# Pre-layernorm graph layer: adjacency product, projection, ReLU and residual add

A Trainium2 kernel in raw Bass, and a series of changes to it. Each change is traced through the code, then its result is given.

The kernel walks 192 steps over packed blocks of `adj`. `sync` loads `raw`, `scalar` copies it to `high`, `vector` subtracts to give `low`, and `tensor` multiplies `high` by both parts of the split normalised input, `h_high` and `h_low`, and `low` by `h_high`, into PSUM banks. In the first group the layernorm statistics are computed in batches beside these steps: `vector` makes means and variances, `scalar` the squares and the ReLU, and `gpsimd` the power and the normalisation. While a later group of column blocks accumulates, the finished banks are drained, projected by `W`, passed through bias and ReLU, added to `x` and stored. All ordering between engines comes from counted semaphores, with ring slots for `raw`, `high`, `low`, `x_sb` and `z_sb`.

## The reference

~~~python
import numpy as np
import jax
import jax.numpy as jnp
def _softmax(x, axis=-1):
    return jax.nn.softmax(x, axis=axis)
def _gelu(x):
    return jax.nn.gelu(x, approximate=True)
def _silu(x):
    return jax.nn.silu(x)
def _sigmoid(x):
    return jax.nn.sigmoid(x)
def _layernorm(x, axis=-1, eps=1e-05):
    m = jnp.mean(x, axis=axis, keepdims=True)
    v = jnp.var(x, axis=axis, keepdims=True)
    return (x - m) / jnp.sqrt(v + eps)
def _scatter_add(tgt, idx, src, axis=0):
    return tgt.at[idx].add(src)
def _segment_sum(src, seg, n):
    return jax.ops.segment_sum(src, seg, n)
kernel_name = 'mk_adj_preln_d1_adj_r2_4ea8b2'
def setup_inputs(seed: int=0):
    np.random.seed(seed)
    _w = jnp.asarray
    def _rec_inputs():
        import jax
        import jax.numpy as jnp
        _gk = jax.random.key(seed)
        x = -0.0002928 + 1 * jax.random.normal(jax.random.fold_in(_gk, 1), (8192, 128), jnp.float32)
        _w = (1.0 + jnp.arange(8192, dtype=jnp.float32)) ** (-0.5)
        _w = _w / _w.mean()
        _pij = jnp.clip(0.000488281 * _w[:, None] * _w[None, :], 0.0, 1.0)
        _a = jax.random.uniform(jax.random.fold_in(_gk, 2), (8192, 8192)) < _pij
        _a = jnp.logical_or(_a, jnp.eye(8192, dtype=bool))
        _af = _a.astype(jnp.float32)
        _af = _af * jax.random.uniform(jax.random.fold_in(_gk, 3), (8192, 8192), jnp.float32, 0.05, 1)
        adj = _af
        return (x, adj)
    x, adj = _rec_inputs()
    def _L0_gnn_setup():
        import jax, jax.numpy as jnp
        import numpy as np
        N, D_IN, D_OUT = (8192, 128, 128)
        key = jax.random.key(seed)
        k1, k2, k3, k4 = jax.random.split(key, 4)
        x = jax.random.normal(k1, (N, D_IN), dtype=jnp.float32)
        adj = jax.random.uniform(k2, (N, N), dtype=jnp.float32)
        W = jax.random.normal(k3, (D_IN, D_OUT), dtype=jnp.float32) / np.sqrt(D_IN)
        b = jax.random.normal(k4, (D_OUT,), dtype=jnp.float32) * 0.01
        return {'x': x, 'adj': adj, 'W': W, 'b': b}
    _L0_gnn_all = _L0_gnn_setup()
    _L0_gnn_in = {k: v for k, v in _L0_gnn_all.items() if k in ('W', 'b')}
    del _L0_gnn_all
    return {'x': x, 'adj': adj, 'L0_gnn_W': _L0_gnn_in['W'], 'L0_gnn_b': _L0_gnn_in['b']}
def reference(x, adj, L0_gnn_W, L0_gnn_b):
    import jax
    import jax.numpy as jnp
    def _L0_gnn_ref(x, adj, W, b):
        import jax, jax.numpy as jnp
        import numpy as np
        N, D_IN, D_OUT = (8192, 128, 128)
        support = jnp.matmul(x, W)
        out = jnp.matmul(adj, support) + b
        return jax.nn.relu(out)
    h = jnp.maximum(_layernorm(x, axis=-1), 0.0)
    x = x + _L0_gnn_ref(h, adj, L0_gnn_W, L0_gnn_b)
    return x
_drawn_inputs = setup_inputs
def setup_inputs(seed=0):
    import zlib
    import numpy as np
    out = dict(_drawn_inputs(seed))
    spreads = {}
    factors = {'L0_gnn_b': 8.0}
    for name, (base, spread) in spreads.items():
        noise = np.random.default_rng([zlib.crc32(name.encode()), seed]).standard_normal(out[name].shape)
        drawn = base * np.exp(spread * noise) if base else spread * noise
        out[name] = jnp.asarray(drawn.astype(out[name].dtype))
    for name, factor in factors.items():
        out[name] = (out[name] * factor).astype(out[name].dtype)
    return out
~~~

## The kernel

This version passes the check below.

~~~python
from contextlib import ExitStack
import concourse.bass as bass
from concourse import mybir
P = 128
BANK = 512
N = 8192
TILES = N // P
COL_BLOCKS = N // BANK
PSUM_BANKS = 8
WIDTHS = [6, 2, 6, 2]
DEPTHS = [1, 2, 1, 2]
FIRST_BLOCK = [0, 6, 8, 14]
FIRST_BANK = [0, 6, 0, 6]
STEPS = [TILES // d for d in DEPTHS]
FIRST_STEP = [sum(STEPS[:g]) for g in range(len(WIDTHS))]
ALL_STEPS = sum(STEPS)
LAST = ALL_STEPS - 1
RAW_SLOTS, HIGH_SLOTS, LOW_SLOTS = 4, 3, 2
WIDEST = max(w * d for w, d in zip(WIDTHS, DEPTHS)) * BANK
OPENING = [1, 1, 2, 2]
BATCHES = [(0, 1), (1, 4)] + [(t, t + 4) for t in range(4, TILES, 4)]
X_SLOTS = 4
Z_SLOTS = 2
DRAIN_AT, DRAIN_EVERY = 3, 4
PROJECT_AFTER, RELU_AFTER, STORE_AFTER = 1, 5, 10
OUT_SLOTS = 2
EPS = 1e-5
ALU = mybir.AluOpType
ACT = mybir.ActivationFunctionType
AXIS = mybir.AxisListType
F32 = mybir.dt.float32
F32R = mybir.dt.float32r
def group_of(t):
    return max(g for g in range(len(WIDTHS)) if FIRST_STEP[g] <= t)
def x_slot(j):
    return max(j - 1, 0) % X_SLOTS
def drained_at(t, after):
    for g in range(len(WIDTHS) - 1):
        for c in range(WIDTHS[g]):
            if FIRST_STEP[g + 1] + DRAIN_AT + c * DRAIN_EVERY + after == t:
                return FIRST_BLOCK[g] + c
    return None
def bank_of(n):
    g = max(g for g in range(len(WIDTHS)) if FIRST_BLOCK[g] <= n)
    return FIRST_BANK[g] + n - FIRST_BLOCK[g]
def gnn_layer(nc, x_rows, x_blocks, adj_groups, W, b, out_blocks):
    with ExitStack() as ctx:
        def sb(name, shape, dt=F32):
            return ctx.enter_context(nc.sbuf_tensor(name, shape, dt))
        def sem(name):
            return ctx.enter_context(nc.semaphore(name))
        raw = sb("raw", [P, RAW_SLOTS, WIDEST])
        high = sb("high", [P, HIGH_SLOTS, WIDEST], F32R)
        low = sb("low", [P, LOW_SLOTS, WIDEST], F32R)
        h_high = sb("h_high", [P, TILES, P], F32R)
        h_low = sb("h_low", [P, TILES, P], F32R)
        x_sb = sb("x_sb", [P, X_SLOTS, BANK])
        z_sb = sb("z_sb", [P, Z_SLOTS, BANK])
        squares = sb("squares", [P, 4, P])
        neg_sum = sb("neg_sum", [P, TILES])
        neg_mean = sb("neg_mean", [P, TILES])
        sum_squares = sb("sum_squares", [P, TILES])
        var_eps = sb("var_eps", [P, TILES])
        minus_half = sb("minus_half", [P, TILES])
        rstd = sb("rstd", [P, TILES])
        W_sb = sb("W_sb", [P, P])
        W_high = sb("W_high", [P, P], F32R)
        W_low = sb("W_low", [P, P], F32R)
        bias = sb("bias", [P, 1])
        sum_high = sb("sum_high", [P, OUT_SLOTS, BANK], F32R)
        sum_low = sb("sum_low", [P, OUT_SLOTS, BANK], F32R)
        relu_out = sb("relu_out", [P, OUT_SLOTS, BANK])
        banks = ctx.enter_context(nc.psum_tensor("banks", [P, PSUM_BANKS, BANK], F32))
        raw_landed = [sem(f"raw_landed{s}") for s in range(RAW_SLOTS)]
        opening_landed = [sem(f"opening_landed{i}") for i in range(len(OPENING))]
        closing_landed = [sem(f"closing_landed{c}") for c in range(WIDTHS[-1])]
        x_landed = [sem(f"x_landed{s}") for s in range(X_SLOTS)]
        x_first_landed = sem("x_first_landed")
        res_landed = [sem(f"res_landed{s}") for s in range(X_SLOTS)]
        params_landed = sem("params_landed")
        constants_ready = sem("constants_ready")
        summed = sem("summed")
        mean_ready = sem("mean_ready")
        squared = sem("squared")
        var_ready = sem("var_ready")
        rstd_ready = sem("rstd_ready")
        z_ready = sem("z_ready")
        h_high_ready = sem("h_high_ready")
        h_low_ready = sem("h_low_ready")
        W_high_ready = sem("W_high_ready")
        W_low_ready = sem("W_low_ready")
        opening_high = sem("opening_high")
        opening_low = sem("opening_low")
        closing_high = sem("closing_high")
        closing_low = sem("closing_low")
        high_ready = sem("high_ready")
        low_ready = sem("low_ready")
        high_used = sem("high_used")
        products_done = sem("products_done")
        closing_products = sem("closing_products")
        sum_high_ready = sem("sum_high_ready")
        sum_low_ready = sem("sum_low_ready")
        projected = sem("projected")
        relu_ready = sem("relu_ready")
        output_ready = sem("output_ready")
        stored = [sem(f"stored{s}") for s in range(X_SLOTS)]
        block = ctx.enter_context(nc.Block())
        def columns(t):
            g = group_of(t)
            return WIDTHS[g] * DEPTHS[g] * BANK
        def landed(t):
            return 16 * len([s for s in range(1, t + 1) if s % RAW_SLOTS == t % RAW_SLOTS])
        def x_landed_count(j):
            return 16 * len([i for i in range(1, j + 1) if x_slot(i) == x_slot(j)])
        def tiles_before(j):
            return BATCHES[j][0]
        @block.sync
        def _(sp):
            def load_x(j):
                if j > X_SLOTS:
                    sp.wait_ge(z_ready, BATCHES[j - X_SLOTS][1])
                first, end = BATCHES[j]
                at = first % 4
                into = x_sb[:, x_slot(j), at * P:(at + end - first) * P]
                sp.dma_start(into, x_rows[:, first * P:end * P]) \
                  .then_inc(x_first_landed if j == 0 else x_landed[x_slot(j)], 16)
            def load_residual(n):
                if n < X_SLOTS:
                    sp.wait_ge(z_ready, TILES)
                else:
                    sp.wait_ge(stored[n % X_SLOTS], 16 * (n // X_SLOTS))
                sp.dma_start(x_sb[:, n % X_SLOTS, :], x_blocks[n]).then_inc(res_landed[n % X_SLOTS], 16)
            def store(n):
                sp.wait_ge(output_ready, n + 1)
                sp.dma_start(out_blocks[n], x_sb[:, n % X_SLOTS, :]).then_inc(stored[n % X_SLOTS], 16)
            load_x(0)
            start = 0
            for i, width in enumerate(OPENING):
                cols = slice(start * BANK, (start + width) * BANK)
                sp.dma_start(raw[:, 0, cols], adj_groups[0][0][:, cols]).then_inc(opening_landed[i], 16)
                start += width
                if i == 0:
                    load_x(1)
                if i == 1:
                    load_x(2)
            sp.dma_start(W_sb[:, :], W).then_inc(params_landed, 16)
            sp.dma_start(bias[:, :], b).then_inc(params_landed, 16)
            for t in range(1, ALL_STEPS):
                g = group_of(t)
                s = t - FIRST_STEP[g]
                if g == 0 and s % 4 == 1 and s // 4 + 3 < len(BATCHES):
                    load_x(s // 4 + 3)
                if t >= RAW_SLOTS:
                    sp.wait_ge(low_ready, t - RAW_SLOTS + 1)
                if t == LAST:
                    half = columns(t) // WIDTHS[g]
                    for c in range(WIDTHS[g]):
                        cols = slice(c * half, (c + 1) * half)
                        sp.dma_start(raw[:, t % RAW_SLOTS, cols], adj_groups[g][s][:, cols]) \
                          .then_inc(closing_landed[c], 16)
                else:
                    sp.dma_start(raw[:, t % RAW_SLOTS, 0:columns(t)], adj_groups[g][s]) \
                      .then_inc(raw_landed[t % RAW_SLOTS], 16)
                n = drained_at(t, 0)
                if n is not None:
                    load_residual(n)
                n = drained_at(t, STORE_AFTER)
                if n is not None:
                    store(n)
            for t in range(ALL_STEPS, ALL_STEPS + STORE_AFTER):
                n = drained_at(t, STORE_AFTER)
                if n is not None:
                    store(n)
            for n in range(FIRST_BLOCK[-1], COL_BLOCKS):
                load_residual(n)
            for n in range(FIRST_BLOCK[-1], COL_BLOCKS):
                store(n)
            for s in range(X_SLOTS):
                sp.wait_ge(stored[s], 16 * (COL_BLOCKS // X_SLOTS))
        @block.gpsimd
        def _(pool):
            nc.gpsimd.memset(minus_half[:, :], -0.5).then_inc(constants_ready, 1)
            pool.wait_ge(constants_ready, 1)
            for j, (first, end) in enumerate(BATCHES):
                pool.wait_ge(var_ready, j + 1)
                nc.gpsimd.tensor_tensor(rstd[:, first:end], var_eps[:, first:end],
                                        minus_half[:, first:end], ALU.pow).then_inc(rstd_ready, 1)
                pool.wait_ge(rstd_ready, j + 1)
                if j >= 3:
                    pool.wait_ge(h_low_ready, BATCHES[j - Z_SLOTS][1])
                for t in range(first, end):
                    cols = slice(t % 4 * P, t % 4 * P + P)
                    nc.gpsimd.tensor_scalar(z_sb[:, x_slot(j) % Z_SLOTS, cols],
                                            x_sb[:, x_slot(j), cols],
                                            neg_mean[:, t:t + 1], rstd[:, t:t + 1],
                                            ALU.add, ALU.mult).then_inc(z_ready, 1)
        @block.scalar
        def _(act):
            def square(j, tiles):
                act.wait_ge(mean_ready, j + 1)
                for t in tiles:
                    cols = slice(t % 4 * P, t % 4 * P + P)
                    if t >= 4:
                        act.wait_ge(squared, t - 3)
                    nc.scalar.activation(squares[:, t % 4, :], x_sb[:, x_slot(j), cols], ACT.Square,
                                         bias=neg_mean[:, t:t + 1],
                                         accum_out=sum_squares[:, t:t + 1]).then_inc(squared, 1)
            def rectify(j):
                first, end = BATCHES[j]
                act.wait_ge(z_ready, end)
                at = first % 4
                nc.scalar.activation(h_high[:, first:end, :],
                                     z_sb[:, x_slot(j) % Z_SLOTS, at * P:(at + end - first) * P]
                                     .rearrange("p (t d) -> p t d", d=P),
                                     ACT.Relu).then_inc(h_high_ready, 1)
            def opening(i):
                start = sum(OPENING[:i])
                cols = slice(start * BANK, (start + OPENING[i]) * BANK)
                act.wait_ge(opening_landed[i], 16)
                nc.scalar.activation(high[:, 0, cols], raw[:, 0, cols], ACT.Copy).then_inc(opening_high, 1)
            def sum_to_high(n):
                if n >= OUT_SLOTS:
                    act.wait_ge(projected, n - OUT_SLOTS + 1)
                nc.scalar.activation(sum_high[:, n % OUT_SLOTS, :], banks[:, bank_of(n), :],
                                     ACT.Copy).then_inc(sum_high_ready, 1)
            def relu(n):
                act.wait_ge(projected, n + 1)
                if n >= OUT_SLOTS:
                    act.wait_ge(output_ready, n - OUT_SLOTS + 1)
                nc.scalar.activation(relu_out[:, n % OUT_SLOTS, :], banks[:, bank_of(n), :], ACT.Relu,
                                     bias=bias[:, 0:1]).then_inc(relu_ready, 1)
            square(0, range(0, 1))
            opening(0)
            rectify(0)
            opening(1)
            square(1, range(1, 4))
            opening(2)
            rectify(1)
            opening(3)
            act.wait_ge(params_landed, 32)
            nc.scalar.activation(W_high[:, :], W_sb[:, :], ACT.Copy).then_inc(W_high_ready, 1)
            for t in range(1, ALL_STEPS):
                g = group_of(t)
                s = t - FIRST_STEP[g]
                if t >= HIGH_SLOTS:
                    act.wait_ge(low_ready, t - HIGH_SLOTS + 1)
                    act.wait_ge(high_used, t - HIGH_SLOTS + 1)
                if t == LAST:
                    half = columns(t) // WIDTHS[g]
                    for c in range(WIDTHS[g]):
                        cols = slice(c * half, (c + 1) * half)
                        act.wait_ge(closing_landed[c], 16)
                        nc.scalar.activation(high[:, t % HIGH_SLOTS, cols], raw[:, t % RAW_SLOTS, cols],
                                             ACT.Copy).then_inc(closing_high, 1)
                else:
                    act.wait_ge(raw_landed[t % RAW_SLOTS], landed(t))
                    nc.scalar.activation(high[:, t % HIGH_SLOTS, 0:columns(t)],
                                         raw[:, t % RAW_SLOTS, 0:columns(t)],
                                         ACT.Copy).then_inc(high_ready, 1)
                j = (t - 1) // 4 + 2
                if g == 0 and j < len(BATCHES):
                    first = BATCHES[j][0]
                    if t % 4 == 1:
                        square(j, range(first, first + 2))
                    if t % 4 == 2:
                        square(j, range(first + 2, first + 4))
                    if t % 4 == 0:
                        rectify(j)
                n = drained_at(t, 0)
                if n is not None:
                    act.wait_ge(products_done, FIRST_STEP[group_of(t)])
                    sum_to_high(n)
                n = drained_at(t, RELU_AFTER)
                if n is not None:
                    relu(n)
            for c in range(WIDTHS[-1]):
                act.wait_ge(closing_products, c + 1)
                sum_to_high(FIRST_BLOCK[-1] + c)
            for c in range(WIDTHS[-1]):
                relu(FIRST_BLOCK[-1] + c)
        @block.vector
        def _(dve):
            def mean(j):
                first, end = BATCHES[j]
                at = first % 4
                if j == 0:
                    dve.wait_ge(x_first_landed, 16)
                else:
                    dve.wait_ge(x_landed[x_slot(j)], x_landed_count(j))
                nc.vector.tensor_reduce(neg_sum[:, first:end],
                                        x_sb[:, x_slot(j), at * P:(at + end - first) * P]
                                        .rearrange("p (t d) -> p t d", d=P),
                                        AXIS.X, ALU.add, negate=True).then_inc(summed, 1)
                dve.wait_ge(summed, j + 1)
                nc.vector.tensor_scalar(neg_mean[:, first:end], neg_sum[:, first:end], 1.0 / P, None,
                                        ALU.mult).then_inc(mean_ready, 1)
            def variance(j):
                first, end = BATCHES[j]
                dve.wait_ge(squared, end)
                nc.vector.tensor_scalar(var_eps[:, first:end], sum_squares[:, first:end], 1.0 / P, EPS,
                                        ALU.mult, ALU.add).then_inc(var_ready, 1)
            def rectified_low(j):
                first, end = BATCHES[j]
                at = first % 4
                dve.wait_ge(h_high_ready, j + 1)
                nc.vector.scalar_tensor_tensor(h_low[:, first:end, :],
                                               z_sb[:, x_slot(j) % Z_SLOTS, at * P:(at + end - first) * P]
                                               .rearrange("p (t d) -> p t d", d=P),
                                               0.0, h_high[:, first:end, :].bitcast(F32),
                                               ALU.max, ALU.subtract).then_inc(h_low_ready, end - first)
            def opening(i):
                start = sum(OPENING[:i])
                cols = slice(start * BANK, (start + OPENING[i]) * BANK)
                dve.wait_ge(opening_high, i + 1)
                last = nc.vector.tensor_tensor(low[:, 0, cols], raw[:, 0, cols],
                                               high[:, 0, cols].bitcast(F32), ALU.subtract)
                last.then_inc(opening_low if i < len(OPENING) - 1 else low_ready, 1)
            def sum_to_low(n):
                dve.wait_ge(sum_high_ready, n + 1)
                nc.vector.tensor_tensor(sum_low[:, n % OUT_SLOTS, :], banks[:, bank_of(n), :],
                                        sum_high[:, n % OUT_SLOTS, :].bitcast(F32),
                                        ALU.subtract).then_inc(sum_low_ready, 1)
            def add_x(n):
                dve.wait_ge(relu_ready, n + 1)
                dve.wait_ge(res_landed[n % X_SLOTS], 16 * (n // X_SLOTS + 1))
                nc.vector.tensor_tensor(x_sb[:, n % X_SLOTS, :], x_sb[:, n % X_SLOTS, :],
                                        relu_out[:, n % OUT_SLOTS, :], ALU.add).then_inc(output_ready, 1)
            mean(0)
            variance(0)
            rectified_low(0)
            opening(0)
            mean(1)
            opening(1)
            variance(1)
            opening(2)
            rectified_low(1)
            opening(3)
            mean(2)
            dve.wait_ge(W_high_ready, 1)
            nc.vector.tensor_tensor(W_low[:, :], W_sb[:, :], W_high[:, :].bitcast(F32),
                                    ALU.subtract).then_inc(W_low_ready, 1)
            for t in range(1, ALL_STEPS):
                g = group_of(t)
                if t >= LOW_SLOTS:
                    dve.wait_ge(products_done, t - LOW_SLOTS + 1)
                if t == LAST:
                    half = columns(t) // WIDTHS[g]
                    for c in range(WIDTHS[g]):
                        cols = slice(c * half, (c + 1) * half)
                        dve.wait_ge(closing_high, c + 1)
                        nc.vector.tensor_tensor(low[:, t % LOW_SLOTS, cols], raw[:, t % RAW_SLOTS, cols],
                                                high[:, t % HIGH_SLOTS, cols].bitcast(F32),
                                                ALU.subtract).then_inc(closing_low, 1)
                else:
                    dve.wait_ge(high_ready, t)
                    nc.vector.tensor_tensor(low[:, t % LOW_SLOTS, 0:columns(t)],
                                            raw[:, t % RAW_SLOTS, 0:columns(t)],
                                            high[:, t % HIGH_SLOTS, 0:columns(t)].bitcast(F32),
                                            ALU.subtract).then_inc(low_ready, 1)
                j = (t - 1) // 4 + 2
                if g == 0 and j < len(BATCHES):
                    if t % 4 == 2:
                        variance(j)
                    if t % 4 == 0:
                        rectified_low(j)
                        if j + 1 < len(BATCHES):
                            mean(j + 1)
                n = drained_at(t, 0)
                if n is not None:
                    sum_to_low(n)
                n = drained_at(t, RELU_AFTER)
                if n is not None:
                    add_x(n)
            for c in range(WIDTHS[-1]):
                sum_to_low(FIRST_BLOCK[-1] + c)
            for c in range(WIDTHS[-1]):
                add_x(FIRST_BLOCK[-1] + c)
        @block.tensor
        def _(pe):
            def product(t, c, k, h, tile, slot, start=False, stop=False):
                g = group_of(t)
                at = (c * DEPTHS[g] + k) * BANK
                return nc.tensor.matmul(banks[:, FIRST_BANK[g] + c, :],
                                        h[:, (t - FIRST_STEP[g]) * DEPTHS[g] + k, :],
                                        tile[:, slot, at:at + BANK], start=start, stop=stop)
            def h_is_there(t, sem_of, counts_tiles):
                if group_of(t) > 0:
                    return
                j = max(j for j in range(len(BATCHES)) if BATCHES[j][0] <= t)
                if t == BATCHES[j][0]:
                    pe.wait_ge(sem_of, BATCHES[j][1] if counts_tiles else j + 1)
            def project(n):
                slot = n % OUT_SLOTS
                out = banks[:, bank_of(n), :]
                if n == 0:
                    pe.wait_ge(W_low_ready, 1)
                pe.wait_ge(sum_low_ready, n + 1)
                nc.tensor.matmul(out, W_high[:, :], sum_high[:, slot, :], start=True, stop=False)
                nc.tensor.matmul(out, W_low[:, :], sum_high[:, slot, :], start=False, stop=False)
                nc.tensor.matmul(out, W_high[:, :], sum_low[:, slot, :], start=False, stop=True) \
                  .then_inc(projected, 1)
            h_is_there(0, h_high_ready, False)
            for i in range(len(OPENING)):
                pe.wait_ge(opening_high, i + 1)
                if i == 0:
                    pe.wait_ge(h_low_ready, 1)
                for c in range(sum(OPENING[:i]), sum(OPENING[:i + 1])):
                    product(0, c, 0, h_high, high, 0, start=True)
                    last = product(0, c, 0, h_low, high, 0)
            last.then_inc(high_used, 1)
            for i in range(len(OPENING)):
                if i < len(OPENING) - 1:
                    pe.wait_ge(opening_low, i + 1)
                else:
                    pe.wait_ge(low_ready, 1)
                for c in range(sum(OPENING[:i]), sum(OPENING[:i + 1])):
                    last = product(0, c, 0, h_high, low, 0)
            last.then_inc(products_done, 1)
            for t in range(1, LAST):
                g = group_of(t)
                s = t - FIRST_STEP[g]
                order = [(c, k) for k in range(DEPTHS[g]) for c in range(WIDTHS[g])]
                opens, closes = s == 0, s == STEPS[g] - 1
                pe.wait_ge(high_ready, t)
                h_is_there(t, h_high_ready, False)
                if opens and g >= 2:
                    pe.wait_ge(relu_ready, FIRST_BLOCK[g - 1])
                for c, k in order:
                    product(t, c, k, h_high, high, t % HIGH_SLOTS, start=opens and k == 0)
                h_is_there(t, h_low_ready, True)
                for c, k in order:
                    last = product(t, c, k, h_low, high, t % HIGH_SLOTS)
                last.then_inc(high_used, 1)
                pe.wait_ge(low_ready, t + 1)
                for c, k in order:
                    last = product(t, c, k, h_high, low, t % LOW_SLOTS, stop=closes and k == DEPTHS[g] - 1)
                last.then_inc(products_done, 1)
                n = drained_at(t, PROJECT_AFTER)
                if n is not None:
                    project(n)
            t = LAST
            g = group_of(t)
            for c in range(WIDTHS[g]):
                pe.wait_ge(closing_high, c + 1)
                for k in range(DEPTHS[g]):
                    product(t, c, k, h_high, high, t % HIGH_SLOTS)
                    product(t, c, k, h_low, high, t % HIGH_SLOTS)
                pe.wait_ge(closing_low, c + 1)
                for k in range(DEPTHS[g]):
                    last = product(t, c, k, h_high, low, t % LOW_SLOTS, stop=k == DEPTHS[g] - 1)
                last.then_inc(closing_products, 1)
            for c in range(WIDTHS[g]):
                project(FIRST_BLOCK[g] + c)
def kernel(x, adj, L0_gnn_W, L0_gnn_b):
    import numpy as np
    import concourse.bacc as bacc
    from concourse.bass_utils import run_bass_kernel_spmd
    nc = bacc.Bacc("TRN2", target_bir_lowering=False, num_devices=1)
    x, adj = np.asarray(x), np.asarray(adj)
    arrays = {
        "x_rows": np.ascontiguousarray(x.reshape(TILES, P, P).transpose(1, 0, 2)).reshape(P, TILES * P),
        "x_blocks": np.ascontiguousarray(x.T.reshape(P, COL_BLOCKS, BANK).transpose(1, 0, 2)),
        "W": np.ascontiguousarray(L0_gnn_W),
        "b": np.ascontiguousarray(L0_gnn_b).reshape(P, 1),
    }
    for g, (first, width, depth) in enumerate(zip(FIRST_BLOCK, WIDTHS, DEPTHS)):
        rows = adj[first * BANK:(first + width) * BANK].reshape(width, BANK, STEPS[g], depth, P)
        arrays[f"adj{g}"] = np.ascontiguousarray(rows.transpose(2, 4, 0, 3, 1)) \
            .reshape(STEPS[g], P, width * depth * BANK)
    ap = {name: nc.dram_tensor(name, a.shape, F32, kind="ExternalInput").ap() for name, a in arrays.items()}
    out = nc.dram_tensor("out_blocks", (COL_BLOCKS, P, BANK), F32, kind="ExternalOutput").ap()
    gnn_layer(nc, ap["x_rows"], ap["x_blocks"], [ap[f"adj{g}"] for g in range(len(WIDTHS))],
              ap["W"], ap["b"], out)
    result = run_bass_kernel_spmd(nc, [arrays], core_ids=[0]).results[0]["out_blocks"]
    return np.ascontiguousarray(result.transpose(0, 2, 1)).reshape(N, P)
~~~

## The check

Each version is built for the chip and then run in the instruction-level simulator with its race detector on. The run must end, and the outputs must be finite and agree with the reference within bounds. A version can fail by a data race (a PSUM bank conflict among them), a semaphore race, a deadlock, NaN or inf, wrong values, a read of memory that it has not written, or a refusal by the build. The simulator fills memory that was never written with NaN and refuses most reads of bytes that still belong to an earlier tile.

## Change 1, to the kernel above

This one passes the check and is taken as given; a later change starts from it.

~~~diff
--- before.py
+++ after.py
@@ -167,9 +167,8 @@
                 n = drained_at(t, STORE_AFTER)
                 if n is not None:
                     store(n)
-            for t in range(ALL_STEPS, ALL_STEPS + STORE_AFTER):
-                n = drained_at(t, STORE_AFTER)
-                if n is not None:
+            for n in range(FIRST_BLOCK[-1] - 2, FIRST_BLOCK[-1]):
+                if not any(drained_at(t, STORE_AFTER) == n for t in range(ALL_STEPS)):
                     store(n)
             for n in range(FIRST_BLOCK[-1], COL_BLOCKS):
                 load_residual(n)
~~~

## Change 2, to the kernel above

~~~diff
--- before.py
+++ after.py
@@ -239,6 +239,7 @@
             opening(3)
             act.wait_ge(params_landed, 32)
             nc.scalar.activation(W_high[:, :], W_sb[:, :], ACT.Copy).then_inc(W_high_ready, 1)
+            square(2, range(4, 8))
             for t in range(1, ALL_STEPS):
                 g = group_of(t)
                 s = t - FIRST_STEP[g]
@@ -257,15 +258,15 @@
                     nc.scalar.activation(high[:, t % HIGH_SLOTS, 0:columns(t)],
                                          raw[:, t % RAW_SLOTS, 0:columns(t)],
                                          ACT.Copy).then_inc(high_ready, 1)
-                j = (t - 1) // 4 + 2
-                if g == 0 and j < len(BATCHES):
-                    first = BATCHES[j][0]
-                    if t % 4 == 1:
-                        square(j, range(first, first + 2))
+                if g == 0:
+                    j = t // 4 + 3
+                    if t % 4 == 1 and j < len(BATCHES):
+                        square(j, range(BATCHES[j][0], BATCHES[j][0] + 2))
                     if t % 4 == 2:
-                        square(j, range(first + 2, first + 4))
-                    if t % 4 == 0:
-                        rectify(j)
+                        if j < len(BATCHES):
+                            square(j, range(BATCHES[j][0] + 2, BATCHES[j][1]))
+                        if j - 1 < len(BATCHES):
+                            rectify(j - 1)
                 n = drained_at(t, 0)
                 if n is not None:
                     act.wait_ge(products_done, FIRST_STEP[group_of(t)])
~~~

On the scalar engine, `square(2)` moves ahead of the step loop, later squares run one batch earlier, and `rectify` moves to steps with `t % 4 == 2`. Two things are to be checked: whether `mean_ready` can reach each count `square` waits for without needing a later `high_ready`, and whether `rectify` fills each `h_high` batch before the tensor engine's `h_high_ready` wait blocks progress.

On `vector`, each `mean` adds one to `mean_ready`. `mean(0)`, `mean(1)` and `mean(2)` precede the step loop, giving 3; `mean(3)` stands at t = 4, behind that step's `dve.wait_ge(high_ready, t)`. On `scalar`, `square(2, range(4, 8))` waits for 3 and passes. At t = 1 the new line `j = t // 4 + 3` gives 3, and `square` first waits for `mean_ready` at 4. Only step 1's Copy has been issued by then, so `high_ready` can reach 1 and no more.

`vector` finishes step 1 and at t = 2 waits for `high_ready` at 2. That increment belongs to scalar's step 2, which stands behind the wait for `mean_ready`, and `mean(3)` stands two steps behind vector's wait. `tensor` stops too, at `pe.wait_ge(high_ready, t)` for t = 2. The circle is closed.

For the second place, `rectify(2)` stands at t = 2 and `tensor` needs batch 2 at t = 4. That order would serve, but `scalar` never gets there.

Verdict: it deadlocks.

Result: the version deadlocked.

~~~text
DeadlockException: Deadlock detected!
simulate(): machine quiescent with 48 timeline(s) still parked — deadlock:
  core 0 I-1759: parked on SemWait { wait: SyncWait { sync_type: semaphore, id: 135, ant_name: Some("high_ready"), wait_mode: sem_ge_imm, wait_value: Some(2), wait_reg: None }, receive_overhead_ns: 7 }
  core 0 I-1761: parked on DeviceAcquire { device: Engine { engine: DVE, component: WAIT_STAGE }, role: OTHER, parts: DeviceParts { mask: 65535, mode: 0 } }
  core 0 I-1763: parked on DeviceAcquire { device: Engine { engine: DVE, component: WAIT_STAGE }, role: OTHER, parts: DeviceParts { mask: 65535, mode: 0 } }
  core 0 I-2578: parked on DeviceAcquire { device: Engine { engine: PE, component: WAIT_STAGE }, role: OTHER, parts: DeviceParts { mask: 65535, mode: 0 } }
[cut]
~~~

## Change 3, to the kernel above

~~~diff
--- before.py
+++ after.py
@@ -332,10 +332,12 @@
             mean(1)
             opening(1)
             variance(1)
+            mean(2)
             opening(2)
             rectified_low(1)
             opening(3)
-            mean(2)
+            variance(2)
+            mean(3)
             dve.wait_ge(W_high_ready, 1)
             nc.vector.tensor_tensor(W_low[:, :], W_sb[:, :], W_high[:, :].bitcast(F32),
                                     ALU.subtract).then_inc(W_low_ready, 1)
@@ -357,14 +359,15 @@
                                             raw[:, t % RAW_SLOTS, 0:columns(t)],
                                             high[:, t % HIGH_SLOTS, 0:columns(t)].bitcast(F32),
                                             ALU.subtract).then_inc(low_ready, 1)
-                j = (t - 1) // 4 + 2
-                if g == 0 and j < len(BATCHES):
+                if g == 0:
+                    j = t // 4 + 3
+                    if t % 4 == 0 and j < len(BATCHES):
+                        mean(j)
                     if t % 4 == 2:
-                        variance(j)
-                    if t % 4 == 0:
-                        rectified_low(j)
-                        if j + 1 < len(BATCHES):
-                            mean(j + 1)
+                        if j < len(BATCHES):
+                            variance(j)
+                        if j - 1 < len(BATCHES):
+                            rectified_low(j - 1)
                 n = drained_at(t, 0)
                 if n is not None:
                     sum_to_low(n)
~~~

On the vector engine, `mean(2)`, `variance(2)` and `mean(3)` run before the step loop, whose `mean` and `variance` calls then work one batch further ahead, with `rectified_low` at `t % 4 == 2`. Two things are to be checked: whether each `mean` finds its `x_sb` batch loaded, and whether `squared` can reach each count `variance` awaits without scalar steps that need a later `low_ready`.

In the step loop `mean(j)` now falls at t = 4m with j = m + 3, and `sync` issues `load_x(m + 3)` at its step 4m + 1. In front of that load `sync` has waited for `low_ready` at 4m - 3 and, from m = 2, for `z_ready` at 4m - 4, where batch m - 1 has its `variance` earlier on `vector`; `mean` itself waits on `x_landed`. `mean(3)`, in the opening, uses the load that `sync` issues at step 1 without a slot wait. The first place holds.

`scalar` is unchanged: `square` takes tiles 8 and 9 at t = 5 and tiles 10 and 11 at t = 6. `vector` calls `variance(3)` at t = 2, and it waits for `squared` at `BATCHES[3][1]` = 12. By then `vector` has added to `low_ready` in `opening(3)`, at t = 1 and at t = 2, which makes 3.

`scalar` passes t = 5, which needs `low_ready` at 3, and brings `squared` to 10. At t = 6 it waits for `low_ready` at 6 - 3 + 1 = 4. The fourth increment is vector's step 3, behind `variance(3)`. The two missing squares are behind scalar's wait, so neither engine moves.

Verdict: it deadlocks.

Result: the version deadlocked.

~~~text
DeadlockException: Deadlock detected!
simulate(): machine quiescent with 19 timeline(s) still parked — deadlock:
  Core 0: DVE waits for ACT, ACT waits for DVE.
  Core 0: DVE is stuck at I-1768 (TensorScalarPtr, kernel.py:300): squared (Sem123) is 10 and must be >= 12. ACT I-729 (Activation, kernel.py:205) would add 1, but comes 3 instructions after I-725, where ACT is stuck; 53 more instructions would add to it.
  Core 0: ACT is stuck at I-725 (EventSemaphore, just before kernel.py:257): low_ready (Sem136) is 3 and must be >= 4. DVE I-1773 (TensorTensor, kernel.py:358) would add 1, bu
~~~

## Change 4, to the kernel above

~~~diff
--- before.py
+++ after.py
@@ -332,10 +332,12 @@
             mean(1)
             opening(1)
             variance(1)
+            mean(2)
             opening(2)
             rectified_low(1)
             opening(3)
-            mean(2)
+            variance(2)
+            mean(3)
             dve.wait_ge(W_high_ready, 1)
             nc.vector.tensor_tensor(W_low[:, :], W_sb[:, :], W_high[:, :].bitcast(F32),
                                     ALU.subtract).then_inc(W_low_ready, 1)
~~~

The vector engine runs `mean(2)` earlier in the opening and calls `variance(2)` and `mean(3)` before the step loop, which itself stays as it was. Two things are to be checked: whether `mean_ready` and `var_ready` still count one increment per batch for `square` and the gpsimd loop, and whether each write of `neg_mean` and `var_eps` is ordered against the reads of those columns.

The unchanged step loop calls `variance(j)` for j = 2 at t = 2 and `mean(j + 1)` for batch 3 at t = 4. With `variance(2)` and `mean(3)` also in the opening, both batches are computed twice, so `var_ready` and `mean_ready` each receive 18 increments for 17 batches. The counts no longer name a batch.

The first `variance(2)` can finish, since `scalar` reaches `squared` = 8 at its step 2, and it raises `var_ready` to 3. That releases `gpsimd` for batch 2, whose `ALU.pow` reads `var_eps[:, 4:8]`. At t = 2 `vector` writes those columns again. After the first `variance(2)`, its waits up to there are on `x_landed`, `summed`, `W_high_ready`, `high_ready`, `products_done` and `squared`. The latest Pool work behind any of them is batch 1's normalisation, through `z_ready` at 4 and `h_high_ready`. Nothing orders the second write after the read, so it races.

The surplus counts are a further fault: `var_ready` at 4 would release batch 3 before `variance(3)`. It is met later, because that count comes from the racing write itself.

Verdict: it fails with a data race.

Result: the version failed with a data race.

~~~text
RaceCondition: Single-core race (core 0)
WRITE(var_eps) without proper synchronization with prior op READ(var_eps) which is Pool instruction #13, but this WRITE is only synchronized with Pool instructions through #12.
Prior Instruction I-550 :  PL TensorTensor wait:S[var_ready]>=3 out=[dt.float32@rstd_set+4:[[64, 128], [1, 4]]] in=[dt.float32@var_eps_set+4:[[64, 128], [1, 4]], dt.float32@minus_half_set+4:[[64, 128], [1, 4]]] op=AluOpType.pow  update:S[rstd_ready]++1
[cut]
~~~

## Change 5, to the kernel above

~~~diff
--- before.py
+++ after.py
@@ -143,13 +143,15 @@
                     load_x(1)
                 if i == 1:
                     load_x(2)
+                if i == 2:
+                    load_x(3)
             sp.dma_start(W_sb[:, :], W).then_inc(params_landed, 16)
             sp.dma_start(bias[:, :], b).then_inc(params_landed, 16)
             for t in range(1, ALL_STEPS):
                 g = group_of(t)
                 s = t - FIRST_STEP[g]
-                if g == 0 and s % 4 == 1 and s // 4 + 3 < len(BATCHES):
-                    load_x(s // 4 + 3)
+                if g == 0 and s % 4 == 1 and s // 4 + 4 < len(BATCHES):
+                    load_x(s // 4 + 4)
                 if t >= RAW_SLOTS:
                     sp.wait_ge(low_ready, t - RAW_SLOTS + 1)
                 if t == LAST:
~~~

The sync engine issues `load_x(3)` during the opening, and each load of `x` in the step loop fetches one batch further ahead. Two things are to be checked: whether the `z_ready` wait in `load_x` can be met by steps whose `raw` loads are already issued, and whether that wait covers every read of the `x_sb` slot that the load overwrites.

At step 4m + 1 `sync` now calls `load_x(m + 4)`, for m = 0 to 12; batches 0 to 3 load in the opening. From m = 1 the wait is for `z_ready` at `BATCHES[m][1]` = 4m, with raw loads through step 4m issued. Batch 1's statistics lie in the opening. For m of 2 and more, batch m's last `square` and `variance(m)` stand at step 4m - 6. Pool's `h_low_ready` wait is met by `rectified_low(m - 2)`, at step 4m - 12 or in the opening. No later raw load is needed.

Slots 2 and 3 are fresh for `load_x(3)` and `load_x(4)`. Later, `x_slot(m + 4)` equals `x_slot(m)`. Pool reads batch m after `var_ready` reaches m + 1; `vector` raises that after `squared` reaches 4m, and each square follows `mean_ready`, which follows `summed`. The Trainium skill's "GPSIMD Engine Reference" says an instruction completes when all eight cores have finished, and that a core starts the next after its share, so a count of 4m covers tiles 0 to 4m - 1. All three readers are done.

Verdict: it passes the check.

Result: the version passed the check.

## Change 6, on top of change 1

~~~diff
--- before.py
+++ after.py
@@ -56,7 +56,7 @@
         h_low = sb("h_low", [P, TILES, P], F32R)
         x_sb = sb("x_sb", [P, X_SLOTS, BANK])
         z_sb = sb("z_sb", [P, Z_SLOTS, BANK])
-        squares = sb("squares", [P, 4, P])
+        squares = sb("squares", [P, P])
         neg_sum = sb("neg_sum", [P, TILES])
         neg_mean = sb("neg_mean", [P, TILES])
         sum_squares = sb("sum_squares", [P, TILES])
@@ -199,9 +199,7 @@
                 act.wait_ge(mean_ready, j + 1)
                 for t in tiles:
                     cols = slice(t % 4 * P, t % 4 * P + P)
-                    if t >= 4:
-                        act.wait_ge(squared, t - 3)
-                    nc.scalar.activation(squares[:, t % 4, :], x_sb[:, x_slot(j), cols], ACT.Square,
+                    nc.scalar.activation(squares[:, :], x_sb[:, x_slot(j), cols], ACT.Square,
                                          bias=neg_mean[:, t:t + 1],
                                          accum_out=sum_squares[:, t:t + 1]).then_inc(squared, 1)
             def rectify(j):
~~~

The buffer `squares` shrinks from four slots to one, and `square` no longer waits on `squared` before writing it. Two things are to be checked: whether successive Square activations may write the same bytes of `squares` with no semaphore between them, and whether `squared` still tells `variance` that every `sum_squares` column it reads is written.

Every Square activation now writes the same `squares[:, :]`. `square` waits for `mean_ready` once per call and then issues its tiles with no wait between them. `square(0, range(0, 1))` writes tile 0. `square(1, range(1, 4))` is ordered after it, because `vector` runs `mean(1)` behind `variance(0)`, which waited for `squared` at 1. Inside that second call, tile 1 and tile 2 write the same 128 columns and no semaphore stands between them. The Trainium skill's "ScalarE: Activation LUTs" says back-to-back ACTIVATEs overlap, so issue order does not finish the first write before the second begins. The write for tile 2 races with the write for tile 1.

At the second place, each activation fills its own `sum_squares` column and adds one. `variance(1)` waits for 4, and `mean(2)`, which later squares need, comes after it on `vector`, so those four are tiles 0 to 3. That count still holds.

No line reads `squares`, so what lands there reaches no output; the ordering that the race detector demands is what is broken.

Verdict: it fails with a data race.

Result: the version failed with a data race.

~~~text
RaceCondition: Single-core race (core 0)
WRITE(squares) without proper synchronization with prior op WRITE(squares) which is Activation instruction #5, but this WRITE is only synchronized with Activation instructions through #3.
Prior Instruction I-679 : ACT Activation wait:S[mean_ready]>=2 out=[dt.float32@squares_set:[[128, 128], [1, 128]], dt.float32@sum_squares_set+1:[[64, 128], [1, 1]]] in=[dt.float32@x_sb_set+128:[[2048, 128], [1, 128]], dt.float32@neg_mean_set+1:[[64, 128], [1, 1]], 1, 0] func=ActivationFunctionType.Square  update:S[squared]++1
[cut]
~~~

## Change 7, on top of change 5

~~~diff
--- before.py
+++ after.py
@@ -8,10 +8,10 @@
 COL_BLOCKS = N // BANK
 PSUM_BANKS = 8
 WIDTHS = [6, 2, 6, 2]
-DEPTHS = [1, 2, 1, 2]
+DEPTHS = [1, 3, 1, 3]
 FIRST_BLOCK = [0, 6, 8, 14]
 FIRST_BANK = [0, 6, 0, 6]
-STEPS = [TILES // d for d in DEPTHS]
+STEPS = [-(-TILES // d) for d in DEPTHS]
 FIRST_STEP = [sum(STEPS[:g]) for g in range(len(WIDTHS))]
 ALL_STEPS = sum(STEPS)
 LAST = ALL_STEPS - 1
@@ -21,8 +21,8 @@
 BATCHES = [(0, 1), (1, 4)] + [(t, t + 4) for t in range(4, TILES, 4)]
 X_SLOTS = 4
 Z_SLOTS = 2
-DRAIN_AT, DRAIN_EVERY = 3, 4
-PROJECT_AFTER, RELU_AFTER, STORE_AFTER = 1, 5, 10
+DRAIN_AT = [3, 6, 8, 11, 13, 16]
+PROJECT_AFTER, RELU_AFTER, STORE_AFTER = 1, 4, 9
 OUT_SLOTS = 2
 EPS = 1e-5
 ALU = mybir.AluOpType
@@ -32,12 +32,15 @@
 F32R = mybir.dt.float32r
 def group_of(t):
     return max(g for g in range(len(WIDTHS)) if FIRST_STEP[g] <= t)
+def depth_of(t):
+    g = group_of(t)
+    return min(DEPTHS[g], TILES - (t - FIRST_STEP[g]) * DEPTHS[g])
 def x_slot(j):
     return max(j - 1, 0) % X_SLOTS
 def drained_at(t, after):
     for g in range(len(WIDTHS) - 1):
         for c in range(WIDTHS[g]):
-            if FIRST_STEP[g + 1] + DRAIN_AT + c * DRAIN_EVERY + after == t:
+            if FIRST_STEP[g + 1] + DRAIN_AT[c] + after == t:
                 return FIRST_BLOCK[g] + c
     return None
 def bank_of(n):
@@ -107,13 +110,11 @@
         block = ctx.enter_context(nc.Block())
         def columns(t):
             g = group_of(t)
-            return WIDTHS[g] * DEPTHS[g] * BANK
+            return WIDTHS[g] * depth_of(t) * BANK
         def landed(t):
             return 16 * len([s for s in range(1, t + 1) if s % RAW_SLOTS == t % RAW_SLOTS])
         def x_landed_count(j):
             return 16 * len([i for i in range(1, j + 1) if x_slot(i) == x_slot(j)])
-        def tiles_before(j):
-            return BATCHES[j][0]
         @block.sync
         def _(sp):
             def load_x(j):
@@ -241,6 +242,7 @@
             opening(3)
             act.wait_ge(params_landed, 32)
             nc.scalar.activation(W_high[:, :], W_sb[:, :], ACT.Copy).then_inc(W_high_ready, 1)
+            square(2, range(4, 8))
             for t in range(1, ALL_STEPS):
                 g = group_of(t)
                 s = t - FIRST_STEP[g]
@@ -259,15 +261,15 @@
                     nc.scalar.activation(high[:, t % HIGH_SLOTS, 0:columns(t)],
                                          raw[:, t % RAW_SLOTS, 0:columns(t)],
                                          ACT.Copy).then_inc(high_ready, 1)
-                j = (t - 1) // 4 + 2
-                if g == 0 and j < len(BATCHES):
-                    first = BATCHES[j][0]
-                    if t % 4 == 1:
-                        square(j, range(first, first + 2))
+                if g == 0:
+                    j = t // 4 + 3
+                    if t % 4 == 1 and j < len(BATCHES):
+                        square(j, range(BATCHES[j][0], BATCHES[j][0] + 2))
                     if t % 4 == 2:
-                        square(j, range(first + 2, first + 4))
-                    if t % 4 == 0:
-                        rectify(j)
+                        if j < len(BATCHES):
+                            square(j, range(BATCHES[j][0] + 2, BATCHES[j][1]))
+                        if j - 1 < len(BATCHES):
+                            rectify(j - 1)
                 n = drained_at(t, 0)
                 if n is not None:
                     act.wait_ge(products_done, FIRST_STEP[group_of(t)])
@@ -334,10 +336,12 @@
             mean(1)
             opening(1)
             variance(1)
+            mean(2)
             opening(2)
             rectified_low(1)
             opening(3)
-            mean(2)
+            variance(2)
+            mean(3)
             dve.wait_ge(W_high_ready, 1)
             nc.vector.tensor_tensor(W_low[:, :], W_sb[:, :], W_high[:, :].bitcast(F32),
                                     ALU.subtract).then_inc(W_low_ready, 1)
@@ -359,14 +363,15 @@
                                             raw[:, t % RAW_SLOTS, 0:columns(t)],
                                             high[:, t % HIGH_SLOTS, 0:columns(t)].bitcast(F32),
                                             ALU.subtract).then_inc(low_ready, 1)
-                j = (t - 1) // 4 + 2
-                if g == 0 and j < len(BATCHES):
+                if g == 0:
+                    j = t // 4 + 3
+                    if t % 4 == 0 and j < len(BATCHES):
+                        mean(j)
                     if t % 4 == 2:
-                        variance(j)
-                    if t % 4 == 0:
-                        rectified_low(j)
-                        if j + 1 < len(BATCHES):
-                            mean(j + 1)
+                        if j < len(BATCHES):
+                            variance(j)
+                        if j - 1 < len(BATCHES):
+                            rectified_low(j - 1)
                 n = drained_at(t, 0)
                 if n is not None:
                     sum_to_low(n)
@@ -381,7 +386,7 @@
         def _(pe):
             def product(t, c, k, h, tile, slot, start=False, stop=False):
                 g = group_of(t)
-                at = (c * DEPTHS[g] + k) * BANK
+                at = (c * depth_of(t) + k) * BANK
                 return nc.tensor.matmul(banks[:, FIRST_BANK[g] + c, :],
                                         h[:, (t - FIRST_STEP[g]) * DEPTHS[g] + k, :],
                                         tile[:, slot, at:at + BANK], start=start, stop=stop)
@@ -421,7 +426,7 @@
             for t in range(1, LAST):
                 g = group_of(t)
                 s = t - FIRST_STEP[g]
-                order = [(c, k) for k in range(DEPTHS[g]) for c in range(WIDTHS[g])]
+                order = [(c, k) for k in range(depth_of(t)) for c in range(WIDTHS[g])]
                 opens, closes = s == 0, s == STEPS[g] - 1
                 pe.wait_ge(high_ready, t)
                 h_is_there(t, h_high_ready, False)
@@ -435,7 +440,7 @@
                 last.then_inc(high_used, 1)
                 pe.wait_ge(low_ready, t + 1)
                 for c, k in order:
-                    last = product(t, c, k, h_high, low, t % LOW_SLOTS, stop=closes and k == DEPTHS[g] - 1)
+                    last = product(t, c, k, h_high, low, t % LOW_SLOTS, stop=closes and k == depth_of(t) - 1)
                 last.then_inc(products_done, 1)
                 n = drained_at(t, PROJECT_AFTER)
                 if n is not None:
~~~

The two-block groups take three row tiles a step, with a shorter last step through `depth_of`; drains follow a list, and statistics run a batch earlier. Two things are to be checked: whether the `adj` arrays packed in `kernel` have the shape that `STEPS` and `columns` describe, and whether the tensor engine's `LAST` products touch only tiles existing in `h_high`, `h_low`, `high` and `low`.

`STEPS` now rounds up, so the groups with depth 3 have -(-64 // 3) = 22 steps. In `kernel`, group 1 takes the rows of blocks 6 and 7, 1,024 rows of 8,192 columns. The unchanged `.reshape(width, BANK, STEPS[g], depth, P)` asks for 22 * 3 * 128 = 8,448 columns in each row. Group 0, with depth 1 and 64 steps, fits exactly; group 1 is 256 columns short per row, and numpy cannot reshape it. The packing has no form for the shorter last step, where `depth_of` is min(3, 64 - 63) = 1 and `columns` is 1,024.

The second place holds another fault. `LAST` is step 171, the twenty-second of group 3, yet its loops still run `for k in range(DEPTHS[g])`, three values. With s = 21, `product` indexes `h_high` at 63, 64 and 65, and tiles end at 63; k = 1 for c = 0 also reads the columns of c = 1. The packing comes first, because `kernel` reshapes before it calls `gnn_layer`, so no instruction is built.

Verdict: the build refuses it.

Result: the version was refused by the build.

~~~text
ValueError: cannot reshape array of size 8388608 into shape (2,512,22,3,128)
  line 474, in kernel: rows = adj[first * BANK:(first + width) * BANK].reshape(width, BANK, STEPS[g], depth, P)
~~~
